# A change to a kernel

A Trainium2 kernel in raw Bass. Each change is traced through the code before it is run; then its result is given, and at the end why.

## The kernel

This version passes the check below. Parts that the changes do not touch are left out, as marked.

~~~python
from contextlib import ExitStack
import concourse.bass as bass
from concourse import mybir
F32 = mybir.dt.float32
F16 = mybir.dt.float16
BF16 = mybir.dt.bfloat16
I32 = mybir.dt.int32
ALU = mybir.AluOpType
ACT = mybir.ActivationFunctionType
AX = mybir.AxisListType
N = 1250
NT = 10
P = N // NT
D = 768
KD = D // 128
# ... lines 16 to 22 left out
EDGES = 41250
ER = 128
RB = 4
EROWS = 324
EG = 3
EGP = EROWS // EG
WIN = 32
NW = 40
SPLIT = 4
SLO = 314
PADNODE = NW * WIN - 1
BIG = 1.0e30
MH = 8
MD = D // MH
RF = 256
NE = 32
# ... lines 39 to 50 left out
EPS = 1e-5
class Chain:
    def __init__(self, eng, sem):
        self.eng, self.sem, self.base, self.i, self.per, self.j = eng, sem, 0, 0, 0, 0
# ... lines 55 to 61 left out
    def __call__(self, ins):
        self.j += 1
        ins.then_inc(self.sem, 1)
        self.eng.wait_ge(self.sem, self.i * self.per + (self.base + self.j))
# ... lines 66 to 68 left out
    def sem(self, name):
        self.sems.append(self.nc.alloc_semaphore(name=name))
        return self.sems[-1]
# ... lines 72 to 76 left out
def rows_dma(eng, dst, src, sem):
    eng.dma_start(dst[0:PM], src[0:PM]).then_inc(sem, 16)
    eng.dma_start(dst[PM:P], src[PM:P]).then_inc(sem, 16)
def sb(nc, st, name, shape, dt=F32):
    return st.enter_context(nc.sbuf_tensor(name, shape, dt))
def pb(nc, st, name, shape, dt=F32):
    return st.enter_context(nc.psum_tensor(name, shape, dt))
def refine_rstd(step, dve, rstd, std, veps, tmp):
    step(dve.reciprocal(rstd, std))
    step(dve.tensor_tensor(tmp, rstd, rstd, ALU.mult))
# ... lines 87 to 105 stand in the diff
        mv = sb(nc, st, "mv", [P, NT, 2])
        std = sb(nc, st, "std", [P, NT])
# ... lines 108 to 114 stand in the diff
        sf = sb(nc, st, "edge_sf", [EGP, EG, ER])
        hi = sb(nc, st, "edge_hi", [EGP, EG, ER])
        key = sb(nc, st, "edge_key", [EGP, EG, ER])
        slo = sb(nc, st, "edge_slo", [EGP, EG, ER])
        rng = sb(nc, st, "edge_rng", [EGP, 2, EG])
        row = sb(nc, st, "edge_row", [EGP, EG])
        row1 = sb(nc, st, "edge_row1", [EGP, 2, EG])
        win = sb(nc, st, "edge_win", [EGP, NW])
        c1 = sb(nc, st, "edge_c1", [EGP, NW])
        best = sb(nc, st, "edge_best", [EGP, 2, NW])
        allb = sb(nc, st, "edge_allb", [EGP, 2, NW])
        spi = sb(nc, st, "edge_spi", [EGP, 2, NW], I32)
# ... lines 127 to 160 stand in the diff
            for part in range(2, SPLIT):
                step(dve.scalar_tensor_tensor(hi[:], sf[:], float(part * SLO), hi[:], ALU.is_ge, ALU.add))
            step(dve.scalar_tensor_tensor(slo[:], hi[:], -float(SLO), sf[:], ALU.mult, ALU.add))
# ... lines 164 to 169 stand in the diff
            step(dve.memset(best[:], 0.0))
            for g in range(EG):
                step(dve.tensor_scalar(c1[:], win[:], float(WIN - 1), rng[:, 0, g:g + 1], ALU.add, ALU.is_ge))
                step(dve.scalar_tensor_tensor(c1[:], win[:], rng[:, 1, g:g + 1], c1[:], ALU.is_le, ALU.mult))
                for e in range(2):
                    ins = dve.scalar_tensor_tensor(best[:, e, :], c1[:], row1[:, e, g:g + 1], best[:, e, :],
                                                   ALU.mult, ALU.max)
                    if (g, e) == (EG - 1, 1):
# ... lines 178 to 208 stand in the diff
            step(dve.tensor_scalar(allb[:, 1, :], allb[:, 1, :], float(RB - 1), None, ALU.add))
            step(dve.scalar_tensor_tensor(allb[:, 1, :], allb[:, 0, :], float(RB), allb[:, 1, :], ALU.add, ALU.max))
# ... lines 211 to 231 stand in the diff
            pe.wait_ge(key_ready, 1)
            for j, s in enumerate((key, slo)):
                for g in range(EG):
                    last = pe.transpose(T[j][:, g * EGP:(g + 1) * EGP], s[:, g, :], ident[0:EGP, 0:EGP])
                last.then_inc(turned, 1)
            for t in range(NT):
                pe.wait_ge(xn_ready, t + 1)
                if t >= 2:
# ... lines 240 to 246 stand in the diff
    KH = KD // 2
    HH, A, HT = MH // 2, MD + 1, NT // 2
    feat, exped, num, num_used = (cx.sem(tag + s) for s in ("feat", "exped", "num", "num_used"))
    dve_step = cx.sem(tag + "num_step")
    wa_step = cx.sem(tag + "wa_step")
    with ExitStack() as st:
        junk = sb(nc, st, tag + "junk", [128, 2, C1])
        phiq = [sb(nc, st, tag + f"phiq{b}", [128, 2, N]) for b in range(2)]
        den = sb(nc, st, tag + "den", [P, 2, HT])
        F = [pb(nc, st, tag + f"F{j}", [128, 512]) for j in range(6)]
        R = [pb(nc, st, tag + f"R{j}", [P, HT, A]) for j in range(2)]
# ... lines 258 to 295 left out
        def _(dve):
# ... lines 297 to 299 left out
            for k in range(KH):
                dve.wait_ge(slice_loaded[k], 16)
                for s in range(2):
                    for h in range(H1):
# ... lines 304 to 306 left out
                        dve.tensor_tensor_reduce(out=junk[:, n % 2, :], in0=ws[k][:, h * C1:(h + 1) * C1],
                                                 in1=ab[:, s, h * C1:(h + 1) * C1], scale=1.0, scalar=0.0,
                                                 op0=ALU.mult, op1=ALU.add,
                                                 accum_out=wa[:, half * KH + k, col:col + 1]).then_inc(wa_step, 1)
                        n += 1
            dve.sem_inc(num_used, 2)
            with dve.Fori(0, HH // 2) as i:
                step.start(i, 8)
                for b in range(2):
                    for j in range(2):
# ... lines 317 to 320 left out
                        dve.tensor_tensor(attn[:, j * HT:(j + 1) * HT, bass.ds((i * 2 + b) * MD + half * HH * MD, MD)],
                                          R[j][:, :, 0:MD], den[:, j, :].unsqueeze(2).to_broadcast([P, HT, MD]),
                                          ALU.mult).then_inc(num_used, 1)
            step.end(HH // 2)
def proj_phase(nc, cx, attn, w, w_loaded, proj_b, gnn_b2, x, x1_dram, ident, W2, a_src2, a_dst2, wa2):
    (loaded, x_loaded, staged, turned, copied_a, copied_d, projected, stored, stores) = (
        cx.sem("proj_" + s) for s in ("loaded", "x_loaded", "staged", "turned", "copied_a", "copied_d", "projected",
# ... lines 328 to 332 left out
    with ExitStack() as st:
# ... lines 334 to 336 left out
        bias = sb(nc, st, "proj_bias", [128, 2, D])
# ... lines 338 to 344 left out
        def _(sp):
            sp.dma_start(bias[:, 0, :], proj_b.partition_broadcast(128)).then_inc(loaded, 16)
            sp.dma_start(bias[:, 1, :], gnn_b2.partition_broadcast(128)).then_inc(loaded, 16)
# ... lines 348 to 354 left out
            with sp.Fori(0, NT) as t:
                sp.wait_ge(stored, t * 2 + 4)
                for lo, n in ((0, PM), (PM, P - PM)):
                    sp.dma_start(x1_dram[bass.ds(t * P + lo, n), :],
                                 xr[lo:lo + n, bass.ds(t, 1), :].rearrange("p o d -> p (o d)")).then_inc(stores, 16)
# ... lines 360 to 403 left out
        def _(dve):
# ... lines 405 to 410 left out
            def add(t):
                row = xr[:, bass.ds(t, 1), :]
                dve.tensor_tensor(row, row, bias[0:P, 0:1, :], ALU.add).then_inc(biased, 1)
                dve.wait_ge(biased, t + 2)
                for j in range(2):
                    dve.wait_ge(projected, 2 * t + (j + 5))
                    col = xr[:, bass.ds(t, 1), j * 384:(j + 1) * 384]
                    dve.tensor_tensor(col, Y[j][:].unsqueeze(1), col, ALU.add).then_inc(stored, 1)
            turn(0, 0)
            turn(1, 1)
            dve.wait_ge(loaded, 32)
            dve.tensor_tensor(bias[:, 0, :], bias[:, 0, :], bias[:, 1, :], ALU.add).then_inc(biased, 1)
            dve.wait_ge(x_loaded, 32)
            dve.wait_ge(biased, 1)
            def attention_columns(k):
# ... lines 426 to 429 left out
                for s in range(2):
# ... lines 431 to 433 left out
                    dve.tensor_tensor_reduce(out=junk[:, s, :], in0=w2s[:, k, :], in1=a2[:, s, :], scale=1.0,
                                             scalar=0.0, op0=ALU.mult, op1=ALU.add,
# ... lines 436 to 438 left out
                if t + 2 < NT:
                    turn(t + 2, t % 2)
                if t >= 2:
                    for k in range(2 * (t - 2), 2 * (t - 1)):
                        attention_columns(k)
def load_mix_weights(sp, half, wqkvT, qkv_b, w, brow, w_loaded, b_loaded):
    HW = D // 2
    for c in range(3):
        cols = slice(c * D + half * HW, c * D + (half + 1) * HW)
# ... lines 448 to 454 stand in the diff
    SCALE = MD ** -0.5
    RING = 4
    PER = NW // (2 * NT)
    tag = f"mix{half}_"
    (q_done, k_done, v_done, q_evac, k_evac, v_evac, qsq, ksq, q_ready, k_ready, q_turned, k_turned, qT_done, kT_done,
     phi, exped, kv_step, kv_copied, consts) = (
# ... lines 461 to 468 stand in the diff
    slice_loaded = [cx.sem(tag + f"slice_loaded{k}") for k in range(KD // 2)]
    with ExitStack() as st:
        qT = sb(nc, st, tag + "qT", [A, HH, N])
        kv = sb(nc, st, tag + "kv", [128, HH, 2, A])
        ws = [sb(nc, st, tag + f"w1_slice{k}", [128, F1]) for k in range(KD // 2)]
        ab = sb(nc, st, tag + "a", [128, 2, F1])
        with ExitStack() as st1:
            qs = sb(nc, st1, tag + "qs", [P, 2, HH, A])
            sq = sb(nc, st1, tag + "sq", [P, 2, HH, MD])
            nrm = sb(nc, st1, tag + "nrm", [P, 2, HH])
            vs = sb(nc, st1, tag + "vs", [P, HH, A])
# ... lines 480 to 489 stand in the diff
            G = [pb(nc, st1, tag + f"G{j}", [P, HW]) for j in range(3)]
            TQ = pb(nc, st1, tag + "TQ", [A, HH, P])
            PH = pb(nc, st1, tag + "PH", [P, 2, RF])
            KV = [pb(nc, st1, tag + f"KV{j}", [128, 2, 2, A]) for j in range(2)]
            S = pb(nc, st1, tag + "count_S", [128, SLO])
            block = st1.enter_context(nc.Block())
            def span(eng, win):
                lo = eng.value_load(spans[0:1, win:win + 1], min_val=0, max_val=EROWS // RB - 1)
                hi = eng.value_load(spans[0:1, NW + win:NW + win + 1], min_val=1, max_val=EROWS // RB)
                return lo, hi
            @block.sync
            def _(sp):
                sp.dma_start(ab[:, 0, :], a_src.rearrange("h c -> (h c)").partition_broadcast(128)
                             ).then_inc(a_loaded, 16)
                sp.dma_start(ab[:, 1, :], a_dst.rearrange("h c -> (h c)").partition_broadcast(128)
                             ).then_inc(a_loaded, 16)
                for k in range(KD // 2):
                    row = (half * (KD // 2) + k) * 128
                    sp.dma_start(ws[k][:], gnn_w1[row:row + 128, :]).then_inc(slice_loaded[k], 16)
                for i in range(PER * NT):
                    win = half * PER * NT + i
                    sp.wait_ge(s_evac, i + 1)
                    sp.dma_start(ct_dram[win * 128:(win + 1) * 128, :], cout[i % 2][:]).then_inc(s_stored[i % 2], 16)
                for b in range(2):
# ... lines 514 to 526 stand in the diff
                dve.wait_ge(b_loaded, 48 * (half + 1))
                if half == 0:
                    dve.wait_ge(rf_loaded, 16)
# ... lines 530 to 536 stand in the diff
                        win = half * PER * NT + i
                        lo, hi = span(dve, win)
                        with dve.Fori(lo, hi) as r:
                            n = dve.snap(turn)
                            s = dve.snap(n & (RING - 1), min_val=0, max_val=RING - 1)
                            dve.wait_ge(used, n)
                            dve.scalar_tensor_tensor(CA[:, bass.ds(s * RB, RB), :],
                                                     ikey[:].unsqueeze(1).to_broadcast([128, RB, 128]),
                                                     off[:, win:win + 1],
                                                     keyT[:, bass.ds(r * RB, RB)].unsqueeze(2)
                                                     .to_broadcast([128, RB, 128]), ALU.add, ALU.is_equal)
                            for b in range(RB):
                                last = dve.tensor_scalar(CB[:, bass.ds(s * RB + b, 1), :], islo[:].unsqueeze(1),
                                                         sloT[:, bass.ds(r * RB + b, 1)], None, ALU.is_equal)
                            last.then_inc(hot, 1)
                            dve.reg_add(turn, turn, 1)
                    pair = ((q_done, q_turned, q_evac, qsq, q_ready), (k_done, k_turned, k_evac, ksq, k_ready))
                    for t in range(NT):
                        for c, (done, turned, evac, squared, ready) in enumerate(pair):
# ... lines 556 to 558 left out
                            dve.scalar_tensor_tensor(qs[:, c, :, 0:MD], G[c][:].rearrange("p (h d) -> p h d", d=MD),
                                                     SCALE, brow[0:P, c, :].rearrange("p (h d) -> p h d", d=MD),
                                                     ALU.mult, ALU.add).then_inc(evac, 1)
# ... lines 562 to 578 left out
            def _(act):
                def keep_counts(i):
                    act.wait_ge(counted, i + 1)
                    if i >= 2:
                        act.wait_ge(s_stored[i % 2], 16 * (i // 2))
                    act.activation(cout[i % 2][:], S[:], ACT.Copy).then_inc(s_evac, 1)
                for t in range(NT):
                    for c, (evac, squared, ready) in enumerate(((q_evac, qsq, q_ready), (k_evac, ksq, k_ready))):
# ... lines 587 to 589 left out
                        act.activation(sq[:, c, :, :], qs[:, c, :, 0:MD], ACT.Square).then_inc(squared, 1)
# ... lines 591 to 605 left out
            def _(pe):
                pe.sem_inc(used, RING)
                def gemm(c, t, done, evac):
                    if t == 0:
                        pe.wait_ge(w_loaded[c], 16 * (half + 1))
# ... lines 611 to 625 left out
                def features(t, j):
# ... lines 627 to 629 left out
                    for h in range(2):
                        last = pe.matmul(PH[:, h, :], kT[:, 2 * j + h, :], rfT[:], start=True, stop=True,
                                         skip_group_check=True)
                    last.then_inc(phi, 1)
                def keys_values(t, stop):
                    pe.wait_ge(exped, 2 * t + 2)
                    pe.wait_ge(v_evac, t + 1)
                    for h in range(HH):
                        for m in range(2):
                            last = pe.matmul(KV[h // 2][:, h % 2, m, :], phik[:, h, m * 128:(m + 1) * 128],
                                             vs[:, h, :], start=False, stop=stop, skip_group_check=True)
                    last.then_inc(kv_step, 1)
                pe.wait_ge(consts, 2)
# ... lines 643 to 649 stand in the diff
                        if i >= 1:
                            pe.wait_ge(s_evac, i)
                        pe.matmul(S[:], czero[:], islo[:], start=True, stop=False, skip_group_check=True)
                        with pe.Fori(lo, hi) as _:
                            n = pe.snap(count)
                            s = pe.snap(n & (RING - 1), min_val=0, max_val=RING - 1)
                            pe.wait_ge(hot, n)
                            for b in range(RB):
                                last = pe.matmul(S[:], CA[:, bass.ds(s * RB + b, 1), :].rearrange("p o k -> p (o k)"),
                                                 CB[:, bass.ds(s * RB + b, 1), :].rearrange("p o k -> p (o k)"),
                                                 start=False, stop=False, skip_group_check=True)
                            last.then_inc(used, 1)
                            pe.reg_add(count, count, 1)
                        pe.matmul(S[:], czero[:], islo[:], start=False, stop=True, skip_group_check=True
                                  ).then_inc(counted, 1)
# ... lines 665 to 683 left out
def first_layer_phase(nc, cx, W1, xnT, wa, ident, al, alT_dram, ct_dram, c_dram, mask_dram, mT_dram, h):
# ... lines 685 to 689 left out
    rows_loaded, looped, masked, maxed, turned, copied, m_ready, m_turned, m_copied, m_stored, consts = (
        cx.sem("mask_" + s) for s in ("rows_loaded", "looped", "masked", "maxed", "turned", "copied", "m_ready",
# ... lines 692 to 697 left out
    with ExitStack() as st:
# ... lines 699 to 710 left out
        T = [[pb(nc, st, f"mask_T{b}{j}", [128, 512]) for j in range(3)] for b in range(2)]
# ... lines 712 to 744 left out
        def _(pool):
            pool.memset(large[:], BIG).then_inc(consts, 1)
            pool.memset(h[:, :, :, C1:C1 + 1], 1.0)
            for t in range(NT):
# ... lines 749 to 751 left out
                pool.wait_ge(copied, t + 1)
# ... lines 753 to 757 left out
        def _(dve):
            step = Chain(dve, dve_step)
            def loop(t):
# ... lines 761 to 763 left out
                dve.tensor_tensor(diag, diag, ident[0:P, 0:P], ALU.add).then_inc(looped, 1)
# ... lines 765 to 783 left out
            dve.scalar_tensor_tensor(m[:], big[:], SLOPE, big[:], ALU.mult, ALU.max).then_inc(m_ready, 1)
# ... lines 785 to 789 left out
        def _(act):
# ... lines 791 to 793 left out
            def make_mask(t):
# ... lines 795 to 799 left out
                act.activation(mk[b][:], ct[b][:], ACT.Relu, scale=-BIG, bias=large[:]).then_inc(masked, 1)
            def keep_counts(t):
# ... lines 802 to 807 left out
                last.then_inc(copied, 1)
            act.wait_ge(consts, 1)
# ... lines 810 to 823 left out
        def _(pe):
# ... lines 825 to 844 left out
            for g in range(1, UNITS):
                unit(g)
                t = (g - MASK0) // 2
                if g >= MASK0 and (g - MASK0) % 2 == 0 and t < NT:
# ... lines 849 to 851 left out
                    if t >= 2:
                        pe.wait_ge(copied, t - 1)
# ... lines 854 to 857 left out
                if g == MAX_UNIT:
                    pe.wait_ge(copied, NT)
# ... lines 860 to 864 left out
def gat1_phase(nc, cx, b1, h, al, alT_dram, mT_dram, c_dram, h1T_dram, ident):
    (e_ready, exp_done, w_ready, agg, mn_ready, exp_mn, elu_ready, turned, t_evac, dve_step, b_loaded) = (
        cx.sem("gat1_" + s) for s in
        ("e_ready", "exp_done", "w_ready", "agg", "mn_ready", "exp_mn", "elu_ready", "turned", "t_evac", "dve_step",
         "b_loaded"))
# ... lines 870 to 874 left out
    with ExitStack() as st:
# ... lines 876 to 886 left out
        T = [pb(nc, st, f"gat1_T{b}", [128, 4, P]) for b in range(2)]
# ... lines 888 to 913 left out
        def _(dve):
            def steps(before):
                made = [0]
                def step(ins):
                    made[0] += 1
                    ins.then_inc(dve_step, 1)
                    dve.wait_ge(dve_step, before + made[0])
# ... lines 921 to 925 left out
            def scores(hd, t, hb):
# ... lines 927 to 936 left out
                dve.tensor_tensor(e[b][:], u[:], rows[hb][0:P, 1:2, t * P:(t + 1) * P].to_broadcast([P, NT, P]),
                                  ALU.subtract).then_inc(e_ready, 1)
            def weights(hd, t):
# ... lines 940 to 943 left out
                dve.tensor_tensor(wt[b][:], e[b][:], cnt[b][:], ALU.mult).then_inc(w_ready, 1)
            def normalise(hd, t, left):
                b, g = t % 2, hd * NT + t
                step = steps(g * STEPS + (6, 4, 2)[left])
                dve.wait_ge(agg, g + 3)
                dve.wait_ge(turned, g + 1)
                step(dve.tensor_scalar(rden[b][:], Z[b][1][:, HC:HC + 1], 1e-16, None, ALU.add))
                step(dve.reciprocal(rden[b][:], rden[b][:]))
                dve.scalar_tensor_tensor(o[b][:, 0:HC], Z[b][0][:], rden[b][:],
                                         brow[0:P, bass.ds(hd * C1, HC)], ALU.mult, ALU.add)
                step(dve.scalar_tensor_tensor(o[b][:, HC:C1], Z[b][1][:, 0:HC], rden[b][:],
                                              brow[0:P, bass.ds(hd * C1 + HC, HC)], ALU.mult, ALU.add))
                if not (isinstance(g, int) and g == 0):
                    dve.wait_ge(elu_ready, g)
                dve.tensor_scalar(mn[b][:], o[b][:], 0.0, None, ALU.min).then_inc(mn_ready, 1)
# ... lines 959 to 979 left out
        def _(act):
# ... lines 981 to 986 left out
            def body(hd, hb, first, last):
                for t in range(NT):
# ... lines 989 to 998 left out
                    act.activation(oT[b][:], T[b][:], ACT.Copy).then_inc(t_evac, 1)
# ... lines 1000 to 1035 left out
def gat2_project_phase(nc, cx, W2, wa2, h1T_dram, mask_dram, ident, h2, al2, al2T_dram, m2T_dram, x1_dram, x1,
# ... lines 1037 to 1040 left out
    projected, ev_first, ev_second, ext_ready, turned, copied, stored = (
# ... lines 1042 to 1049 left out
    with ExitStack() as st:
# ... lines 1051 to 1055 left out
        row = sb(nc, st, "gat2p_row", [128, N])
# ... lines 1057 to 1060 left out
        T = [pb(nc, st, f"gat2p_T{j}", [2, 4, P]) for j in range(3)]
# ... lines 1062 to 1090 left out
        def _(dve):
# ... lines 1092 to 1097 left out
            for j in range(3):
                dve.wait_ge(turned, j + 1)
                dve.tensor_copy(alT[:, 4 * j * P:(4 * j + width[j]) * P],
                                T[j][:, 0:width[j], :].rearrange("p t d -> p (t d)")).then_inc(copied, 1)
            dve.wait_ge(row_loaded, 16)
            dve.wait_ge(mask_loaded, 32 * NT)
            for t in range(NT):
                if t >= 1:
                    dve.wait_ge(maxed, t)
                dve.tensor_tensor_reduce(out=junk[:], in0=row[0:P, :], in1=mask[:, t, :], scale=1.0, scalar=-3.0e38,
                                         op0=ALU.subtract, op1=ALU.max, accum_out=big[:, t:t + 1]).then_inc(maxed, 1)
# ... lines 1109 to 1111 left out
            dve.scalar_tensor_tensor(m[:], big[:], SLOPE, big[:], ALU.mult, ALU.max).then_inc(m_ready, 1)
            for j in range(3):
                dve.wait_ge(m_turned, j + 1)
                dve.tensor_copy(mT[:, 4 * j * P:(4 * j + width[j]) * P],
                                T[j][0:1, 0:width[j], :].rearrange("p t d -> p (t d)")).then_inc(m_copied, 1)
        @block.scalar
        def _(act):
            def evacuate(t):
                act.wait_ge(projected, NT + t + 1)
                act.activation(h2[:, t, HW:D], Y[t % 2][1][:, 0:HW], ACT.Copy).then_inc(ev_second, 1)
            evacuate(0)
            act.wait_ge(copied, 3)
            act.dma_start(al2T_dram, alT[:]).then_inc(stored, 16)
            act.wait_ge(stored, 16)
            act.dma_start(row[:], al2T_dram[0, :].partition_broadcast(128)).then_inc(row_loaded, 16)
# ... lines 1127 to 1252 left out
def route_norm_phase(nc, cx, load_next, x1, stats, wg, wge, bg, bge, xn2_dram, ident, lg):
    (stats_done, sqrt_done, xn_ready, turned, ev_d, ev_a, w_loaded, mm, lg_done, zeroed) = (
        cx.sem("rn_" + s) for s in
        ("stats_done", "sqrt_done", "xn_ready", "turned", "ev_d", "ev_a", "w_loaded", "mm", "lg_done", "zeroed"))
# ... lines 1257 to 1260 left out
    with ExitStack() as st:
        mv = sb(nc, st, "rn_mv", [P, NT, 2])
        std = sb(nc, st, "rn_std", [P, NT])
        veps = sb(nc, st, "rn_veps", [P, NT])
        tmp = sb(nc, st, "rn_tmp", [P, NT])
        rstd = sb(nc, st, "rn_rstd", [P, NT])
# ... lines 1267 to 1269 left out
        xn = [sb(nc, st, f"rn_xn{b}", [P, D]) for b in range(2)]
        xT = [sb(nc, st, f"rn_xT{b}", [128, KD, P]) for b in range(2)]
        T = [[pb(nc, st, f"rn_T{b}{j}", [128, 3, P]) for j in range(2)] for b in range(2)]
# ... lines 1273 to 1296 left out
        def _(dve):
# ... lines 1298 to 1307 left out
            def scaled(t, b, before):
                dve.wait_ge(turned, t + 1)
                dve.wait_ge(stored[b], before * 32)
                dve.tensor_scalar(xn[b][:], x1[:, bass.ds(t, 1), :], mv[:, bass.ds(t, 1), 0],
                                  rstd[:, bass.ds(t, 1)], ALU.subtract, ALU.mult).then_inc(xn_ready, 1)
            def copy(t, b):
                dve.wait_ge(turned, t + 3)
                dve.wait_ge(mm, t + 1)
                dve.tensor_copy(xT[b][:, 0:3, :], T[b][0][:]).then_inc(ev_d, 1)
# ... lines 1317 to 1332 left out
        def _(act):
            act.sem_inc(ev_a, 2)
            act.wait_ge(stats_done, 1)
            act.activation(std[:], veps[:], ACT.Sqrt).then_inc(sqrt_done, 1)
            with act.Fori(0, NT // 2) as i:
                for b in range(2):
                    act.wait_ge(turned, i * 2 + (b + 3))
                    act.wait_ge(mm, i * 2 + (b + 1))
                    act.activation(xT[b][:, 3:6, :], T[b][1][:], ACT.Copy).then_inc(ev_a, 1)
        @block.tensor
        def _(pe):
# ... lines 1344 to 1346 left out
            def turn(t, b):
                pe.wait_ge(xn_ready, t + 1)
# ... lines 1349 to 1368 left out
def route_phase(nc, cx, lg, x1, b2, out, ident, codes, posm, etab, offs, total, ntile, tstart):
    (consts, exp_in, exp_out, sel_ready, counted, comb_ready, turned, copied, mm, summed, b2_loaded, stored) = (
        cx.sem("rt_" + s) for s in
        ("consts", "exp_in", "exp_out", "sel_ready", "counted", "comb_ready", "turned", "copied", "mm", "summed",
         "b2_loaded", "stored"))
# ... lines 1374 to 1379 left out
    with ExitStack() as st:
# ... lines 1381 to 1408 left out
        T = [pb(nc, st, f"rt_T{j}", [NE, 4, P]) for j in range(3)]
# ... lines 1410 to 1414 left out
        def _(sp):
            sp.dma_start(b2s[:], b2).then_inc(b2_loaded, 16)
            sp.wait_ge(consts, CONSTS)
            sp.dma_start(out[N:N + SLOT, :], zero[:]).then_inc(stored, 16)
            for t in range(NT):
                sp.wait_ge(summed, 2 * t + 2)
                for lo, n in ((0, PM), (PM, P - PM)):
                    sp.dma_start(out[t * P + lo:t * P + lo + n, :], x1[lo:lo + n, t, :]).then_inc(stored, 16)
            sp.wait_ge(stored, 16 * (2 * NT + 1))
        @block.gpsimd
        def _(pool):
            kw = dict(allow_small_or_imprecise_dtypes=True)
# ... lines 1427 to 1430 left out
            pool.iota(ip[:], [[0, NT * NE]], base=0, channel_multiplier=1, **kw).then_inc(pre, 1)
            pool.iota(it[:], [[1, NT], [0, NE]], base=0, channel_multiplier=0, **kw).then_inc(pre, 1)
            pool.wait_ge(pre, 4)
            pool.affine_select(out=low[:], in_=low[:], compare_op=ALU.is_gt, fill=0.0, base=0,
                               pattern=[[1, P]], channel_multiplier=-1).then_inc(consts, 1)
            pool.memset(ones[:], 1.0).then_inc(consts, 1)
            pool.memset(zero[:], 0.0).then_inc(consts, 1)
            for strict, op in enumerate((ALU.is_ge, ALU.is_gt)):
                pool.affine_select(out=tri[:, strict, :], in_=tri[:, strict, :], compare_op=op, fill=0.0, base=0,
                                   pattern=[[1, NE]], channel_multiplier=-1).then_inc(consts, 1)
            pool.iota(turn[:, 0, :], [[1, NTAB]], base=0, channel_multiplier=0, **kw).then_inc(consts, 1)
            pool.iota(turn[:, 1, :], [[SLOT, NTAB]], base=0, channel_multiplier=0, **kw).then_inc(consts, 1)
            pool.tensor_copy(codes[:, :, :, 0], ip[:]).then_inc(consts, 1)
            pool.tensor_copy(codes[:, :, :, 1], it[:]).then_inc(consts, 1)
            pool.memset(codes[:, :, :, 2:3], 1.0).then_inc(consts, 1)
            pool.memset(cum[:, 0, :], 0.0).then_inc(consts, 1)
        @block.vector
        def _(dve):
# ... lines 1449 to 1452 left out
            for s, (l, a, n) in enumerate(((gl, NT, NG), (el, TG, EPG))):
# ... lines 1454 to 1464 left out
                dve.tensor_tensor(gate[s][:], l[:], mx[s][:].unsqueeze(2).to_broadcast([P, a, n]),
                                  ALU.subtract).then_inc(exp_in, 1)
# ... lines 1467 to 1473 left out
            dve.tensor_tensor(sele[:], sel[1][:], g4(sel[0]), ALU.mult).then_inc(sel_ready, 1)
            dve.tensor_tensor(comb[:], gate[1][:], g4(gate[0]), ALU.mult).then_inc(comb_ready, 1)
# ... lines 1476 to 1479 left out
            dve.wait_ge(consts, CONSTS)
# ... lines 1481 to 1490 left out
            for j in range(3):
                dve.wait_ge(turned, j + 1)
                dve.tensor_copy(cT[:, 4 * j:4 * j + width[j], :], T[j][:, 0:width[j], :]).then_inc(copied, 1)
# ... lines 1494 to 1499 left out
            dve.wait_ge(counted, 2)
# ... lines 1501 to 1523 left out
        def _(pe):
            pe.wait_ge(sel_ready, 1)
            pe.wait_ge(consts, CONSTS)
            rhs = sele[:].rearrange("p a e -> p (a e)")
            pe.matmul(PW[:], low[:], rhs, start=True, stop=True).then_inc(counted, 1)
            pe.matmul(PT[:], ones[:], rhs, start=True, stop=True).then_inc(counted, 1)
# ... lines 1530 to 1551 left out
            pe.wait_ge(copied, 3)
# ... lines 1553 to 1558 left out
def load_expert(eng, W1, W2, weights, w_loaded, e, b):
    w1, w2 = weights
    eng.dma_start(w1[:, b, :, :], W1[e, :, :, :].rearrange("o p k n -> p (o k) n")).then_inc(w_loaded[b], 16)
    eng.dma_start(w2[:, b, :, :], W2[e, :, :, :].rearrange("o p k n -> p (o k) n")).then_inc(w_loaded[b], 16)
def expert_phase(nc, cx, W1, W2, weights, b1T, w_loaded, b1_loaded, xn2_dram, out, ident, codes, posm, etab, offs,
# ... lines 1564 to 1572 left out
    with ExitStack() as st:
# ... lines 1574 to 1608 left out
        def _(pool):
            kw = dict(allow_small_or_imprecise_dtypes=True)
            pool.iota(iot[:], [[1, SLOT]], base=0, channel_multiplier=0, **kw).then_inc(consts, 1)
            pool.iota(pad[:], [[0, 1]], base=N, channel_multiplier=1, **kw).then_inc(consts, 1)
# ... lines 1613 to 1636 left out
        def _(dve):
            def find(n):
# ... lines 1639 to 1642 left out
                dve.scalar_tensor_tensor(Q[:], posm[:, :, bass.ds(e, 1)].to_broadcast([P, NT, SLOT]),
                                         offs[:, bass.ds(at, 1)],
                                         iot[:].unsqueeze(1).to_broadcast([P, NT, SLOT]),
                                         ALU.subtract, ALU.is_equal).then_inc(q_ready, 1)
            def indices(n):
# ... lines 1648 to 1658 left out
                dve.tensor_tensor(ids[:, slot], idf[:, 0:1], idf[:, 1:2], ALU.subtract).then_inc(ids_ready, 1)
# ... lines 1660 to 1662 left out
                dve.tensor_scalar(idG[:], ids[:, slot], 1.0, None, ALU.mult).then_inc(idx_ready, 1)
# ... lines 1664 to 1666 left out
            def second(n):
                slot = slot_of(dve, n)
                dve.wait_ge(added, n * 16)
                dve.tensor_scalar(idS[:], ids[:, slot], 1.0, None, ALU.mult).then_inc(idS_ready, 1)
                dve.wait_ge(gemm2, n + 1)
                dve.tensor_scalar(y[:, 0:384], PY[0][:], gate[:, slot], None, ALU.mult).then_inc(y_d, 1)
            dve.wait_ge(consts, 2)
# ... lines 1674 to 1686 left out
        def _(act):
# ... lines 1688 to 1697 left out
            def second(n):
# ... lines 1699 to 1702 left out
                act.activation(y[:, 384:768], PY[1][:], ACT.Copy, scale=gate[:, slot]).then_inc(y_a, 1)
            act.wait_ge(consts, 2)
# ... lines 1705 to 1779 left out
def build(nc, ins, out):
    x = ins["x"]
    dram = lambda name, *shape: nc.dram_tensor(name, shape, F32).ap()
    with ExitStack() as st:
        cx = Ctx(nc)
# ... lines 1785 to 1789 left out
        ct_dram = dram("ct_dram", NW * 128, SLO)
# ... lines 1791 to 1793 left out
        ident = sb(nc, st, "ident", [128, 128])
        wa2 = sb(nc, st, "gnn_wa2", [128, KF, 2])
        with ExitStack() as st1:
            xnT = sb(nc, st1, "xnT", [128, KD, N])
            wa = sb(nc, st1, "gnn_wa", [128, KD, 2 * H1])
            keyT = sb(nc, st1, "keyT", [128, EROWS])
            sloT = sb(nc, st1, "sloT", [128, EROWS])
            spans = sb(nc, st1, "spans", [1, 2 * NW], I32)
            with ExitStack() as st2:
                attn = sb(nc, st2, "attn", [P, NT, D])
# ... lines 1804 to 1809 stand in the diff
                mix_loaded = [cx.sem(f"mix_w_loaded{c}") for c in range(3)]
                def load_half(half):
                    return lambda eng: load_mix_weights(eng, half, ins["L0_mix_qkv_w"], ins["L0_mix_qkv_b"], w_qkv,
                                                        b_qkv, mix_loaded, mix_b_loaded)
# ... lines 1814 to 1825 stand in the diff
            al = sb(nc, st1, "al", [P, NT, 2 * H1])
            h = sb(nc, st1, "h", [P, NT, H1, C1 + 1])
            first_layer_phase(nc, cx, ins["L0_gnn_W1"], xnT, wa, ident, al, alT_dram, ct_dram, c_dram, mask_dram,
                              mT_dram, h)
            cx.clear()
            gat1_phase(nc, cx, ins["L0_gnn_b1"], h, al, alT_dram, mT_dram, c_dram, h1T_dram, ident)
        x1 = sb(nc, st, "x1", [P, NT, D])
        x1_loaded = cx.sem("x1_loaded")
        stats = sb(nc, st, "x1_stats", [P, NT, 2, 6])
        with ExitStack() as st1:
            h2 = sb(nc, st1, "h2", [P, NT, D + 1])
            al2 = sb(nc, st1, "al2", [P, NT, 2])
# ... lines 1838 to 1855 left out
        def load_experts(eng):
            eng.dma_start(b1T[:], ins["L0_ffn_b1"]).then_inc(b1_loaded, 16)
# ... lines 1858 to 1864 left out
def kernel(**inputs):
# ... lines 1866 to 1869 left out
    ins = {k: nc.dram_tensor(f"in_{k}", a.shape, mybir.dt.from_np(a.dtype), kind="ExternalInput").ap()
# ... lines 1871 to 1875 left out
~~~

## The check

Each version is built for the chip and then run in the instruction-level simulator with its race detector on. The run must end, and the outputs must be finite and agree with the reference within bounds. A version can fail by a data race, a semaphore race, a deadlock, NaN or inf, wrong values, a read of memory that it has not written, or a refusal by the build. The simulator fills memory that was never written with NaN and refuses most reads of bytes that still belong to an earlier tile. The race detector takes semaphore waits and drains, with what follows from them, as order. Queue order serves between TensorE's matmuls and transposes, except in the row-tile case below; on another engine it does not order a compute instruction's write after an earlier compute instruction's read, whatever the distance. It also counts as data races, when nothing orders them, two engines on one PSUM bank and 32-partition quadrant, reads included; two matmuls from different row tiles of one tiling mode into one bank and quadrant; and two Pool instructions in which different Q7 cores both read or both write the same 16 partitions, the cores being counted from each operand's start partition. A wait on an engine's compute instruction covers its earlier compute instructions. Most reads of SBUF or PSUM bytes last written under another tensor's name are refused, padding included.

## Change 1, to the kernel above

~~~diff
--- before.py
+++ after.py
@@ -87,19 +87,23 @@
     step(dve.tensor_tensor(tmp, tmp, veps, ALU.mult))
     step(dve.tensor_scalar(tmp, tmp, -0.5, 1.5, ALU.mult, ALU.add))
     step(dve.tensor_tensor(rstd, rstd, tmp, ALU.mult))
-def norm_phase(nc, cx, x, ident, xnT, src, dst, keyT, sloT, spans, rf_dram, rfT, rf_loaded, load_next):
-    x_loaded = [cx.sem(f"norm_x_loaded{h}") for h in range(2)]
-    stats_done, sqrt_done, xn_ready, transposed, used_dve, used_act, id_done = (
+def norm_phase(nc, cx, x, ident, xnT, src, dst, keyT, sloT, spans, counting, rf_dram, rfT, rf_loaded, load_next):
+    GROUPS = ((0, 3), (3, 7), (7, 10))
+    RING = 3
+    x_loaded = [cx.sem(f"norm_x_loaded{t}") for t in range(NT)]
+    stats_done, aggr_done, veps_done, sqrt_done, scale_ready, xn_ready, transposed, used_dve, used_act, id_done = (
         cx.sem(f"norm_{s}") for s in
-        ("stats_done", "sqrt_done", "xn_ready", "transposed", "used_dve", "used_act", "id_done"))
+        ("stats_done", "aggr_done", "veps_done", "sqrt_done", "scale_ready", "xn_ready", "transposed", "used_dve",
+         "used_act", "id_done"))
     blank, loaded, iotas, key_ready, turned, span_ready, span_max, copied = (
         cx.sem("edge_" + s) for s in
         ("blank", "loaded", "iotas", "key_ready", "turned", "span_ready", "span_max", "copied"))
     dve_step = cx.sem("norm_dve_step")
-    HT = NT // 2
-    FULL = EDGES // ER
-    REST = EDGES - FULL * ER
-    LAST = FULL - 2 * EGP
+    ikey, islo, off, czero = counting
+    PE_ROWS = EG * ER
+    FULL = EDGES // PE_ROWS
+    REST = EDGES - FULL * PE_ROWS
+    assert FULL < EGP and EGP * EG == EROWS
     with ExitStack() as st:
         xa = sb(nc, st, "xa", [P, NT, D])
         stats = sb(nc, st, "stats", [P, NT, 2, 6])
@@ -108,7 +112,8 @@
         veps = sb(nc, st, "veps", [P, NT])
         tmp = sb(nc, st, "tmp", [P, NT])
         rstd = sb(nc, st, "rstd", [P, NT])
-        xn = [sb(nc, st, f"xn{b}", [P, D]) for b in range(2)]
+        shift = sb(nc, st, "shift", [P, NT])
+        xn = [sb(nc, st, f"xn{b}", [P, D]) for b in range(RING)]
         di = sb(nc, st, "edge_di", [EGP, EG, ER], I32)
         si = sb(nc, st, "edge_si", [EGP, EG, ER], I32)
         df = sb(nc, st, "edge_df", [EGP, EG, ER])
@@ -127,34 +132,41 @@
         tp = [[pb(nc, st, f"tp{b}{h}", [128, 3, P]) for h in range(2)] for b in range(2)]
         T = [pb(nc, st, f"edge_T{j}", [128, EROWS]) for j in range(2)]
         block = st.enter_context(nc.Block())
+        def load_edges(eng, t, v):
+            for lo, hi_ in ((0, 96), (96, FULL)):
+                eng.dma_start(t[lo:hi_, :, :].rearrange("p g e -> p (g e)"),
+                              v[lo * PE_ROWS:hi_ * PE_ROWS].rearrange("(p e) -> p e", e=PE_ROWS)).then_inc(loaded, 16)
+            eng.dma_start(t[FULL:FULL + 1, :, :].rearrange("p g e -> p (g e)")[:, 0:REST],
+                          v[FULL * PE_ROWS:EDGES].unsqueeze(0)).then_inc(loaded, 16)
         @block.sync
         def _(sp):
             sp.wait_ge(blank, 2)
-            for v, t in ((dst, di), (src, si)):
-                for g in range(2):
-                    sp.dma_start(t[:, g, :], v[g * EGP * ER:(g + 1) * EGP * ER].rearrange("(p e) -> p e", e=ER)
-                                 ).then_inc(loaded, 16)
-                sp.dma_start(t[0:LAST, 2, :], v[2 * EGP * ER:FULL * ER].rearrange("(p e) -> p e", e=ER)
-                             ).then_inc(loaded, 16)
-                sp.dma_start(t[LAST:LAST + 1, 2, 0:REST], v[FULL * ER:EDGES].unsqueeze(0)).then_inc(loaded, 16)
+            load_edges(sp, di, dst)
+            for t in range(0, NT, 2):
+                rows_dma(sp, xa[:, t, :], x[t * P:(t + 1) * P, :], x_loaded[t])
+            sp.dma_start(rfT[0:MD, :], rf_dram).then_inc(rf_loaded, 16)
+            load_next(sp)
         @block.gpsimd
         def _(pool):
+            kw = dict(allow_small_or_imprecise_dtypes=True)
             pool.memset(di[:], PADNODE).then_inc(blank, 1)
             pool.memset(si[:], 0).then_inc(blank, 1)
-            pool.iota(row[:], [[EGP, EG]], base=0, channel_multiplier=1,
-                      allow_small_or_imprecise_dtypes=True).then_inc(iotas, 1)
-            pool.iota(win[:], [[WIN, NW]], base=0, channel_multiplier=0,
-                      allow_small_or_imprecise_dtypes=True).then_inc(iotas, 1)
+            pool.iota(row[:], [[1, EG]], base=0, channel_multiplier=EG, **kw).then_inc(iotas, 1)
+            pool.iota(win[:], [[WIN, NW]], base=0, channel_multiplier=0, **kw).then_inc(iotas, 1)
             pool.memset(ident[:], 0.0).then_inc(id_done, 1)
             pool.wait_ge(id_done, 1)
             pool.affine_select(out=ident[:], in_=ident[:], compare_op=ALU.not_equal, fill=1.0, base=0,
                                pattern=[[-1, 128]], channel_multiplier=1).then_inc(id_done, 1)
+            pool.iota(ikey[:], [[1, 128]], base=0, channel_multiplier=0, **kw)
+            pool.iota(islo[:], [[1, SLO]], base=0, channel_multiplier=0, **kw)
+            pool.iota(off[:], [[WIN * SPLIT, NW]], base=0, channel_multiplier=0, **kw)
+            pool.memset(czero[:], 0.0)
             pool.wait_ge(span_ready, 1)
             pool.partition_all_reduce(allb[:], best[:], EGP, bass.bass_isa.ReduceOp.max).then_inc(span_max, 1)
         @block.vector
         def _(dve):
             step = Chain(dve, dve_step)
-            dve.wait_ge(loaded, 8 * 16)
+            dve.wait_ge(loaded, 6 * 16)
             step(dve.tensor_copy(df[:], di[:]))
             step(dve.tensor_copy(sf[:], si[:]))
             step(dve.tensor_scalar(hi[:], sf[:], float(SLO), None, ALU.is_ge))
@@ -164,6 +176,41 @@
             dve.scalar_tensor_tensor(key[:], df[:], float(SPLIT), hi[:], ALU.mult, ALU.add).then_inc(key_ready, 1)
             step(dve.tensor_reduce(rng[:, 0, :], df[:], AX.X, ALU.min))
             step(dve.tensor_reduce(rng[:, 1, :], df[:], AX.X, ALU.max))
+            def stats_of(lo, hi_):
+                for t in range(lo, hi_):
+                    dve.wait_ge(x_loaded[t], 32)
+                    for h in range(2):
+                        last = dve.bn_stats(stats[:, t, h, :], xa[:, t, h * 384:(h + 1) * 384])
+                    last.then_inc(stats_done, 1)
+            def variance(g):
+                lo, hi_ = GROUPS[g]
+                dve.wait_ge(stats_done, hi_)
+                for t in range(lo, hi_):
+                    last = dve.bn_aggr(mv[:, t, :], stats[:, t, :, :])
+                last.then_inc(aggr_done, 1)
+                dve.wait_ge(aggr_done, g + 1)
+                dve.tensor_scalar(veps[:, lo:hi_], mv[:, lo:hi_, 1], EPS, None, ALU.add).then_inc(veps_done, 1)
+            def scale(g):
+                lo, hi_ = GROUPS[g]
+                dve.wait_ge(sqrt_done, g + 1)
+                refine_rstd(step, dve, rstd[:, lo:hi_], std[:, lo:hi_], veps[:, lo:hi_], tmp[:, lo:hi_])
+                dve.scalar_tensor_tensor(shift[:, lo:hi_], mv[:, lo:hi_, 0], -1.0, rstd[:, lo:hi_], ALU.mult, ALU.mult
+                                         ).then_inc(scale_ready, 1)
+            def copy(t):
+                dve.wait_ge(transposed, t + 1)
+                dve.tensor_copy(xnT[:, 0:3, t * P:(t + 1) * P], tp[t % 2][0][:]).then_inc(used_dve, 1)
+            stats_of(*GROUPS[0])
+            variance(0)
+            stats_of(*GROUPS[1])
+            scale(0)
+            variance(1)
+            stats_of(*GROUPS[2])
+            scale(1)
+            variance(2)
+            copy(0)
+            scale(2)
+            for t in range(1, 4):
+                copy(t)
             dve.wait_ge(iotas, 2)
             step(dve.tensor_scalar(row1[:, 0, :], row[:], -1.0, 1000.0, ALU.mult, ALU.add))
             step(dve.tensor_scalar(row1[:, 1, :], row[:], 1.0, None, ALU.add))
@@ -178,31 +225,13 @@
                         ins.then_inc(span_ready, 1)
                     else:
                         step(ins)
-            for t in range(NT):
-                if t % HT == 0:
-                    dve.wait_ge(x_loaded[t // HT], 32)
-                for h in range(2):
-                    last = dve.bn_stats(stats[:, t, h, :], xa[:, t, h * 384:(h + 1) * 384])
-            step(last)
-            for t in range(NT):
-                last = dve.bn_aggr(mv[:, t, :], stats[:, t, :, :])
-            step(last)
-            dve.tensor_scalar(veps[:], mv[:, :, 1], EPS, None, ALU.add).then_inc(stats_done, 1)
-            dve.wait_ge(sqrt_done, 1)
-            refine_rstd(step, dve, rstd[:], std[:], veps[:], tmp[:])
-            def scaled(t):
-                if t >= 2:
-                    dve.wait_ge(transposed, t - 1)
-                dve.tensor_scalar(xn[t % 2][:], xa[:, t, :], mv[:, t, 0:1], rstd[:, t:t + 1], ALU.subtract, ALU.mult
-                                  ).then_inc(xn_ready, 1)
-            def copy(t):
-                dve.wait_ge(transposed, t + 1)
-                dve.tensor_copy(xnT[:, 0:3, t * P:(t + 1) * P], tp[t % 2][0][:]).then_inc(used_dve, 1)
-            scaled(0)
-            for t in range(NT - 1):
-                scaled(t + 1)
-                copy(t)
-            copy(NT - 1)
+                copy(4 + g)
+            copy(7)
+            for j, dest in enumerate((keyT, sloT)):
+                dve.wait_ge(turned, j + 1)
+                dve.tensor_copy(dest[:].rearrange("k (p g) -> k g p", g=EG),
+                                T[j][:].rearrange("k (g p) -> k g p", g=EG)).then_inc(copied, 1)
+            copy(8)
             dve.wait_ge(span_max, 1)
             step(dve.tensor_scalar(allb[:, 0, :], allb[:, 0, :], -1.0, 1000.0, ALU.mult, ALU.add))
             step(dve.tensor_scalar(allb[:, 0, :], allb[:, 0, :], float(EROWS - RB), None, ALU.min))
@@ -211,21 +240,38 @@
             step(dve.tensor_copy(spi[:], allb[:]))
             step(dve.tensor_scalar(spans[:], spi[0:1, :, :].rearrange("p e w -> p (e w)"), RB.bit_length() - 1, None,
                                    ALU.logical_shift_right))
-            for j, dest in enumerate((keyT, sloT)):
-                dve.wait_ge(turned, j + 1)
-                dve.tensor_copy(dest[:], T[j][:]).then_inc(copied, 1)
+            copy(9)
         @block.scalar
         def _(act):
-            for h in range(2):
-                rows_dma(act, xa[:, h * HT:(h + 1) * HT, :],
-                         x.rearrange("(t p) d -> p t d", p=P)[:, h * HT:(h + 1) * HT, :], x_loaded[h])
-            act.dma_start(rfT[0:MD, :], rf_dram).then_inc(rf_loaded, 16)
-            load_next(act)
-            act.wait_ge(stats_done, 1)
-            act.activation(std[:], veps[:], ACT.Sqrt).then_inc(sqrt_done, 1)
-            for t in range(NT):
+            act.wait_ge(blank, 2)
+            load_edges(act, si, src)
+            for t in range(1, NT, 2):
+                rows_dma(act, xa[:, t, :], x[t * P:(t + 1) * P, :], x_loaded[t])
+            def root(g):
+                lo, hi_ = GROUPS[g]
+                act.wait_ge(veps_done, g + 1)
+                act.activation(std[:, lo:hi_], veps[:, lo:hi_], ACT.Sqrt).then_inc(sqrt_done, 1)
+            def normalise(t):
+                g = [lo <= t < hi_ for lo, hi_ in GROUPS].index(True)
+                act.wait_ge(scale_ready, g + 1)
+                if t >= RING:
+                    act.wait_ge(transposed, t - RING + 1)
+                act.activation(xn[t % RING][:], xa[:, t, :], ACT.Identity, scale=rstd[:, t:t + 1],
+                               bias=shift[:, t:t + 1]).then_inc(xn_ready, 1)
+            def copy(t):
                 act.wait_ge(transposed, t + 1)
                 act.activation(xnT[:, 3:6, t * P:(t + 1) * P], tp[t % 2][1][:], ACT.Copy).then_inc(used_act, 1)
+            root(0)
+            for t in range(3):
+                normalise(t)
+            root(1)
+            copy(0)
+            root(2)
+            for t in range(3, NT):
+                normalise(t)
+                copy(t - 2)
+            copy(NT - 2)
+            copy(NT - 1)
         @block.tensor
         def _(pe):
             pe.wait_ge(id_done, 2)
@@ -240,7 +286,7 @@
                     pe.wait_ge(used_dve, t - 1)
                     pe.wait_ge(used_act, t - 1)
                 for k in range(KD):
-                    last = pe.transpose(tp[t % 2][k // 3][:, k % 3, :], xn[t % 2][:, k * 128:(k + 1) * 128],
+                    last = pe.transpose(tp[t % 2][k // 3][:, k % 3, :], xn[t % RING][:, k * 128:(k + 1) * 128],
                                         ident[0:P, 0:P])
                 last.then_inc(transposed, 1)
 def numerator(nc, cx, tag, half, rfT, qT, kv, attn, a_loaded, slice_loaded, ws, ab, wa, load_next):
@@ -448,7 +494,7 @@
         sp.dma_start(w[:, :, c, :], wqkvT[:, cols].rearrange("(k p) n -> p k n", p=128)).then_inc(w_loaded[c], 16)
         sp.dma_start(brow[:, c, :], qkv_b[cols].partition_broadcast(128)).then_inc(b_loaded, 16)
 def mix_half_phase(nc, cx, half, rfT, rf_loaded, xnT, ident, w, brow, w_loaded, b_loaded, attn, gnn_w1, a_src, a_dst,
-                   wa, keyT, sloT, spans, ct_dram, load_next):
+                   wa, keyT, sloT, spans, counting, ct_dram, load_next):
     HH = MH // 2
     HW = HH * MD
     A = MD + 1
@@ -461,8 +507,8 @@
         cx.sem(tag + s) for s in
         ("q_done", "k_done", "v_done", "q_evac", "k_evac", "v_evac", "qsq", "ksq", "q_ready", "k_ready", "q_turned",
          "k_turned", "qT_done", "kT_done", "k_phi", "k_exped", "kv_step", "kv_copied", "consts"))
-    hot, used, counted, s_evac, c_consts = (
-        cx.sem(tag + "count_" + s) for s in ("hot", "used", "counted", "s_evac", "consts"))
+    hot, used, counted, s_evac = (cx.sem(tag + "count_" + s) for s in ("hot", "used", "counted", "s_evac"))
+    ikey, islo, off, czero = counting
     s_stored = [cx.sem(tag + f"count_stored{b}") for b in range(2)]
     dve_step = cx.sem(tag + "dve_step")
     a_loaded = cx.sem(tag + "a_loaded")
@@ -480,10 +526,6 @@
             kT = sb(nc, st1, tag + "kT", [A, HH, P])
             phik = sb(nc, st1, tag + "phik", [P, HH, RF])
             zero = sb(nc, st1, tag + "zero", [P, 128])
-            ikey = sb(nc, st1, tag + "count_ikey", [128, 128])
-            islo = sb(nc, st1, tag + "count_islo", [128, SLO], F16)
-            off = sb(nc, st1, tag + "count_off", [128, NW])
-            czero = sb(nc, st1, tag + "count_zero", [128, 128], BF16)
             CA = sb(nc, st1, tag + "count_A", [128, RING * RB, 128], BF16)
             CB = sb(nc, st1, tag + "count_B", [128, RING * RB, SLO], BF16)
             cout = [sb(nc, st1, tag + f"count_out{b}", [128, SLO]) for b in range(2)]
@@ -514,13 +556,8 @@
                     sp.wait_ge(s_stored[b], 16 * (PER * NT // 2))
             @block.gpsimd
             def _(pool):
-                kw = dict(allow_small_or_imprecise_dtypes=True)
                 pool.memset(zero[:], 0.0).then_inc(consts, 1)
                 pool.memset(vs[:], 1.0).then_inc(consts, 1)
-                pool.iota(ikey[:], [[1, 128]], base=0, channel_multiplier=0, **kw).then_inc(c_consts, 1)
-                pool.iota(islo[:], [[1, SLO]], base=0, channel_multiplier=0, **kw).then_inc(c_consts, 1)
-                pool.iota(off[:], [[WIN * SPLIT, NW]], base=0, channel_multiplier=0, **kw).then_inc(c_consts, 1)
-                pool.memset(czero[:], 0.0).then_inc(c_consts, 1)
             @block.vector
             def _(dve):
                 step = Chain(dve, dve_step)
@@ -530,7 +567,6 @@
                     step(dve.memset(rfT[MD:A, :], 1.0))
                 step(dve.tensor_scalar(brow[:, 0:2, :], brow[:, 0:2, :], SCALE, None, ALU.mult))
                 dve.wait_ge(consts, 2)
-                dve.wait_ge(c_consts, 4)
                 with dve.register(tag + "count_turn_dve") as turn:
                     dve.reg_mov(turn, 1)
                     def window(i):
@@ -643,7 +679,6 @@
                 for j in range(2):
                     pe.matmul(KV[j][:].rearrange("p h m a -> p (h m a)"), zero[:],
                               vs[:].rearrange("p h a -> p (h a)"), start=True, stop=False, skip_group_check=True)
-                pe.wait_ge(c_consts, 4)
                 with pe.register(tag + "count_turn_pe") as count:
                     pe.reg_mov(count, 1)
                     def window(i, lo, hi):
@@ -1804,6 +1839,8 @@
                 w_qkv = sb(nc, st2, "mix_w", [128, KD, 3, D // 2])
                 b_qkv = sb(nc, st2, "mix_brow", [128, 3, D // 2])
                 rfT = sb(nc, st2, "mix_rfT", [MD + 1, RF])
+                counting = (sb(nc, st2, "count_ikey", [128, 128]), sb(nc, st2, "count_islo", [128, SLO], F16),
+                            sb(nc, st2, "count_off", [128, NW]), sb(nc, st2, "count_zero", [128, 128], BF16))
                 w_proj = w_qkv[:, :, 0:2, :].rearrange("p k c n -> p k (c n)")
                 rf_loaded, proj_loaded, mix_b_loaded = (
                     cx.sem(s) for s in ("mix_rf_loaded", "proj_w_loaded", "mix_b_loaded"))
@@ -1814,12 +1851,12 @@
                 def load_proj(eng):
                     eng.dma_start(w_proj, ins["L0_mix_proj_w"].rearrange("(k p) n -> p k n", p=128)
                                   ).then_inc(proj_loaded, 16)
-                norm_phase(nc, cx, x, ident, xnT, ins["src"], ins["dst"], keyT, sloT, spans, ins["L0_mix_rf"], rfT,
-                           rf_loaded, load_half(0))
+                norm_phase(nc, cx, x, ident, xnT, ins["src"], ins["dst"], keyT, sloT, spans, counting,
+                           ins["L0_mix_rf"], rfT, rf_loaded, load_half(0))
                 for half in range(2):
                     mix_half_phase(nc, cx, half, rfT, rf_loaded, xnT, ident, w_qkv, b_qkv, mix_loaded, mix_b_loaded,
                                    attn, ins["L0_gnn_W1"], ins["L0_gnn_att_src1"], ins["L0_gnn_att_dst1"], wa, keyT,
-                                   sloT, spans, ct_dram, load_half(1) if half == 0 else load_proj)
+                                   sloT, spans, counting, ct_dram, load_half(1) if half == 0 else load_proj)
                 proj_phase(nc, cx, attn, w_proj, proj_loaded, ins["L0_mix_proj_b"], ins["L0_gnn_b2"], x, x1_dram,
                            ident, ins["L0_gnn_W2"], ins["L0_gnn_att_src2"], ins["L0_gnn_att_dst2"], wa2)
             cx.clear()
~~~

### Trace

1. Hunks in order.
- `norm_phase` head: new argument `counting`, `GROUPS`, `RING = 3`, ten `x_loaded`, new `aggr_done`, `veps_done`, `scale_ready`; `PE_ROWS = 384`, `FULL = 107`, `REST = 162`.
- New `shift` [P, NT]; three `xn` buffers.
- `load_edges`; SP loads `di`, even x tiles, `rfT`, weights; Pool's `row` iota changes, and Pool writes `ikey`, `islo`, `off`, `czero` with no increment; `loaded` wait becomes 96.
- DVE: grouped statistics, `scale`, `copy(0..3)` ahead of the span code.
- DVE: `copy(4 + g)`, `copy(7)`, `keyT`/`sloT` copies with a rearrange, `copy(8)`.
- DVE `copy(9)`; ACT loads `si` and odd tiles, gains `root` and `normalise`.
- PE reads `xn[t % RING]`.
- Mix phase: signature, `c_consts`, four local tiles, Pool writes and two waits removed.
- `build`: `counting` allocated in `st2` and passed down.

2. Edge loads. 107 × 384 = 41088 and 41250 − 41088 = 162; 107 < 108 and 108 × 3 = 324, so the assert holds. Each `load_edges` makes three DMAs, over partitions 0–95, 96–106, and 107 columns 0–161. Six DMAs give 96 on `loaded`, and `dve.wait_ge(loaded, 6 * 16)` needs them all. Are the padding memsets ordered first? SP and ACT both run `wait_ge(blank, 2)`, the full count. Each `x_loaded[t]` gets 32 from one `rows_dma` and is waited at 32.

3. Row numbering. Partition p, group g holds edges from (3p + g) × 128, and the iota gives `row` = 3p + g. `T[j]` column g × 108 + p receives `s[:, g, :]` transposed. The destination view `"k (p g) -> k g p"` puts it at column 3p + g of `keyT`, which matches `row`. Partition 107 has group 0 full, 34 edges in group 1 and padding after: rows 321, 322, 323, as before.

4. Statistics chain on DVE. `stats_done` rises once per tile on the second `bn_stats`, which covers the first. `variance` waits 3, 7, 10, each after the `stats_of` that supplies it. `aggr_done` orders `bn_aggr` before the `veps` write, and the same waits precede the read of `mv[:, lo:hi_, 0]` in `scale`. `sqrt_done` ≥ g + 1 orders `std`. `refine_rstd` ends on a stepped write of `rstd`, so `shift` reads it finished. ACT reads `rstd` and `shift` after `scale_ready` ≥ g + 1. Groups use disjoint columns of `veps`, `std`, `tmp`, so nothing is overwritten under a reader. The value x·rstd − mean·rstd equals the old (x − mean)·rstd up to fp32 rounding. The Trainium skill, "ScalarE: Activation LUTs", allows per-partition pointer operands for both scale and bias.

5. Can the queues block each other?
- ACT order: root0, norm 0–2, root1, copy0, root2, then norm t and copy t − 2 for t = 3..9, copy8, copy9.
- DVE order: stats G0, var0, stats G1, scale0, var1, stats G2, scale1, var2, copy0, scale2, copy1–3, span code with copy4–6, copy7, key copies, copy8, copy9.
- root0 needs var0; scale0 needs root0; norm 0–2 need scale0; root1 needs var1; scale1 needs root1, which sits behind norm 0–2 only.
- PE t = 0 needs `id_done`, `key_ready` (before the statistics) and norm0. DVE copy0 and ACT copy0 then pass. root2 needs var2, which precedes DVE copy0; scale2 needs root2.
- PE t = 2 needs `used_dve`, `used_act` ≥ 1, both given by copy0.
- norm3 needs `scale_ready` 2 and `transposed` 1. PE t = 3 needs `xn_ready` 4 and both copy1.
- Middle trip t = 6: norm6 needs `transposed` 4; PE t = 3 needs only earlier ACT entries. ACT copy4 needs PE t = 4, which needs norm4 and copy2 on both.
- norm7 needs scale2, done before DVE copy1. PE t = 9 needs norm9 and copy7 on both; ACT issues copy7 right after norm9, DVE copy7 waits only for PE t = 7.
- `span_max` needs `span_ready`, raised at g = 2 before `copy(6)`.
No cycle appears.

6. Ring and PSUM reuse. norm t overwrites `xn[t % 3]` after `transposed` ≥ t − 2, which is PE finishing tile t − 3: at t = 9, slot 0, value 7, tile 6. `tp[t % 2]` is rewritten after both `used_*` ≥ t − 1; each engine copies tiles 0..9 in order, so the counts mean the same. DVE reads `tp[b][0]`, ACT `tp[b][1]`, separate tensors. `T[j]` is read after `turned` ≥ j + 1 and not rewritten.

7. Neighbours on DVE. The interleaved copies touch `xnT` and `tp` only. In the span loop the next `c1` write follows a stepped `best` update for g = 0, 1, so the inserted `copy(4 + g)` breaks nothing. `key` is written unstepped but read by PE after `key_ready`; `df` is only read afterwards. `dve.wait_ge(iotas, 2)` still stands before `row1`.

8. The constants lost `c_consts`. Who orders the Pool writes before the mix reads? Pool's `partition_all_reduce` follows them and raises `span_max`; a wait on it covers Pool's earlier instructions, and `dve.wait_ge(span_max, 1)` stands before DVE leaves the phase. So DVE's reads of `ikey`, `islo`, `off` are ordered. PE reads `czero` and `islo` in `window`; after DVE's wait comes `copy(9)`, which PE does not wait on in the printed lines. PE's mix waits on DVE (`q_ready`, `s_evac`, `hot`) would carry it, but the first window's position is left out. The passing code already reads `spans`, written after that same DVE wait, on PE in `window`'s caller, whose lines are also left out.

9. Pool against Pool. The Trainium skill, "GPSIMD Engine Reference", warns that consecutive Pool instructions are no barrier between cores. The four new instructions write distinct tensors, each from partition 0 over 128 partitions, so core k writes only partitions 16k to 16k + 15 in each. They read nothing. The all-reduce is still behind `span_ready`. The names are single allocations in `st2`, written once, read in both halves under the same names.

10. Moved loads. `rf_loaded` and the weight semaphores keep their counts, now raised from SP; `load_mix_weights` uses plain `dma_start`. Semaphores grow by 8 + 3 and fall by 2; the total cannot be formed from the printed lines. The constants take 512 + 628 + 160 + 256 = 1556 bytes a partition, now live through all of `st2`; the mix phase's first part is unchanged in sum, `norm_phase` adds 3072 + 40 more. The full SBUF sum depends on left-out shapes.

11. Weighing. No printed line shows a race, a cycle or an index error. The riskiest new access is the read of the un-signalled counting constants in the mix phase, closed on DVE by `dve.wait_ge(span_max, 1)`. Residual risks are PE's first `czero` read, space, and the semaphore total, all on unseen lines. The forecast is a pass.

Verdict before the run: it passes the check (chance of passing: 77 in 100).

### Result

The version passed the check. It also gave the right result on a Trainium2 chip.

## Why change 1 passed

A near version failed with a data race:

~~~text
RaceCondition: Single-core race (core 0)
WRITE(edge_si) without proper synchronization with prior op WRITE(edge_si) that updates edge_loaded to 16, but this WRITE only waited on edge_loaded >= 0. The prior op is SDMA packets on HWDGE queue of Activation (qActDynamicHW) engines 0,1,2,3,4,5,6,7,8,9,10,11,12,13,14,15 (#0 on engine 0).
Prior Instruction I-264 : ACT DMACopy out=[dt.int32@edge_si_set:[[384, 96], [1, 384]]] in=[dt.int32@in_src_set:[[384, 96], [1, 384]]] queue=qActDynamicHW mode=Copy oob_is_err=True cce_op=AluOpType.bypass single_packet=False ant_dge_precooked=True  update:S[edge_loaded]+=16
[cut]
~~~

From that version to this one:

~~~diff
--- before.py
+++ after.py
@@ -244,4 +244,5 @@
         @block.scalar
         def _(act):
+            act.wait_ge(blank, 2)
             load_edges(act, si, src)
             for t in range(1, NT, 2):
~~~

The change moves the `src` load from SP to the ACT queue: `load_edges(act, si, src)`. Pool also writes `si`, with `pool.memset(si[:], 0).then_inc(blank, 1)`. Before the change, `sp.wait_ge(blank, 2)` ordered both edge loads behind the memsets. That wait holds only SP, so ACT needs its own, and `act.wait_ge(blank, 2)` supplies it. The value 2 is the full count, so both memsets have completed.

The deciding rule is the check's: it takes semaphore waits and drains, with what follows from them, as order. The Trainium skill's "Trainium Architecture — The Big Picture" agrees that engines synchronize only through semaphores.

The near version lacks that one line. Its message names I-264 as the prior write: the ACT DMA into `edge_si` over `[[384, 96], [1, 384]]`, which is the first DMA of `load_edges`, partitions 0 to 95. The printed part of the message does not name the later write; in the code the only other writer of those partitions is Pool's memset of `si`, since the other two DMAs of `load_edges` write partitions 96 to 107. In that order the zeros would replace loaded `src` indices (on a chip: not run).

The four counting constants lost `c_consts`. They stay ordered because `dve.wait_ge(consts, 2)` and `pe.wait_ge(consts, 2)` wait on later Pool memsets, and by the check's rule that covers Pool's earlier instructions.

The trace in hindsight. Step 2 decided it: both SP and ACT run `wait_ge(blank, 2)` before their edge loads.

Step 8 is false in "PE's mix waits on DVE (`q_ready`, `s_evac`, `hot`)": `s_evac` is raised by ACT in `keep_counts`.

Step 11 is false in placing PE's first `czero` read "on unseen lines": the printed `pe.wait_ge(consts, 2)` precedes PE's `window` and waits on Pool memsets issued after the constants.

Step 8 rested on left-out lines for the first window's position and `spans`; step 10 did so for the SBUF and semaphore totals. The result settles these: the build accepted space and semaphore count, and no race was reported on `czero` or `islo`.

To carry over. When a DMA load moves to another issuing engine and its destination is first filled by a memset elsewhere, check that the new engine is itself ordered after the memset, for example by its own wait on the memset's semaphore at the full count. When a ready semaphore is removed, look in each reader for a wait on a later compute instruction of the same writing engine.
